# A change to a kernel

A Trainium2 kernel in raw Bass. Each change is traced through the code before it is run; then its result is given, and at the end why.

## The inputs

From the reference program:

~~~python
kernel_name = 'mk_seq_postln_d1_jaxref_r4_5f08f1'
~~~

The reference program's inputs, by name, type and shape:

~~~text
L0_attn_x: float32 [2, 2048, 256]
L0_attn_w_in: float32 [256, 1288]
L0_attn_conv_w: float32 [768, 4]
L0_attn_conv_b: float32 [768]
L0_attn_dt_bias: float32 [8]
L0_attn_a_log: float32 [8]
L0_attn_d_skip: float32 [8]
L0_attn_norm_w: float32 [512]
L0_attn_w_out: float32 [512, 256]
L0_attn_w_fc: float32 [256, 1024]
L0_attn_w_proj: float32 [1024, 256]
L0_ffn_w1_w: float32 [1024, 256]
L0_ffn_w1_s: float32 [1024]
L0_ffn_w2_w: float32 [1024, 256]
L0_ffn_w2_s: float32 [1024]
L0_ffn_h1_w: float32 [1024, 1024]
L0_ffn_h1_s: float32 [1024]
L0_ffn_h2_w: float32 [1024, 1024]
L0_ffn_h2_s: float32 [1024]
L0_ffn_w3_w: float32 [256, 1024]
L0_ffn_w3_s: float32 [256]
~~~

## The kernel

This version passes the check below. Parts that the changes do not touch are left out, as marked.

~~~python
from contextlib import ExitStack
import concourse.bass as bass
from concourse import mybir
F32 = mybir.dt.float32
F32R = mybir.dt.float32r
I32 = mybir.dt.int32
BF16 = mybir.dt.bfloat16
U16 = mybir.dt.uint16
ALU = mybir.AluOpType
ACT = mybir.ActivationFunctionType
AX = mybir.AxisListType
P = 128
TILE = 512
CH = TILE // P
D = 256
KD = D // P
INNER = 512
KI = INNER // P
HEADS = 8
HDIM = INNER // HEADS
CONV = INNER + 2 * P
MC = CONV // P
TAPS = 4
HALO = TAPS - 1
PROJ = 2 * INNER + 2 * P + HEADS
HID = 4 * D
KH = HID // P
EPS_OUT = 1.1920929e-07
# ... lines 29 to 34 stand in the diff
    order = ["xt0", "gb0", "gb1", "xt1"]
    order += ["fc3", "fc4", "fc5"] * mlp
    order += ["xt2", "gb2", "xt3"]
# ... lines 38 to 54 left out
HEAD = orders([f"xbc{m}" for m in CONV_ORDER] + [f"z{c}" for c in range(CH)], ["dtv"])
# ... lines 56 to 60 left out
ACT_BANKS, DVE_BANKS = 2, 3
# ... lines 62 to 72 left out
    def act(self, name):
        return self.base[0] + self.orders[0].index(name)
# ... lines 75 to 82 left out
def ge(eng, s, value):
    if not (isinstance(value, int) and value <= 0):
        eng.wait_ge(s, value)
def post_ln_block(nc, x, x_t, w_in, conv_w, conv_b, dt_bias, a_log, d_skip, norm_w, w_out, w_fc, w_proj,
# ... lines 87 to 99 left out
    with ctx:
        def sb(name, shape, dt=F32, into=ctx):
            return into.enter_context(nc.sbuf_tensor(name, shape, dt))
        def sem(name):
            return ctx.enter_context(nc.semaphore(name))
        class Steps:
# ... lines 106 to 113 left out
            def link(self, ins):
                self.wait(self.mark(ins))
# ... lines 116 to 131 left out
        banks = [ctx.enter_context(nc.psum_tensor(f"bank{i}", [P, 512], F32)) for i in range(8)]
        pj_banks = banks[6:8]
        t_bank = lambda i: banks[B_ACT_BANKS + i % B_DVE_BANKS]
        def turn(pe, t):
            pe.wait_ge(s_x1i, 16 * t + 16)
            for k in range(KD):
                pe.wait_ge(s_td, NBD * t + k + 1)
                for c in range(CH):
                    last = pe.transpose(t_bank(k)[:, c * P:(c + 1) * P], x_in[:, c, k * P:(k + 1) * P], ident[:])
                last.then_inc(s_ti, 1)
# ... lines 142 to 150 left out
        def sum_x1(dve, t):
# ... lines 152 to 155 left out
            for c in range(CH):
                nc.vector.scalar_tensor_tensor(
                    out=x1[:, c, :], in0=pj_banks[c // 2][:, (c % 2) * D:(c % 2 + 1) * D],
                    scalar=r2h[:, c:c + 1], in1=xh[:, c, :], op0=ALU.mult, op1=ALU.add).then_inc(s_pjd, 1)
# ... lines 160 to 164 left out
        def x1_rstd(pool, t):
            pool.wait_ge(s_mv, t + 1)
            nc.gpsimd.tensor_tensor(rsv[:], mv[:, 1, :], eps[:, 3:4].broadcast_to([P, CH]), ALU.pow).then_inc(s_rsv, 1)
        def scale_x1(dve, t):
            dve.wait_ge(s_rsv, t + 1)
            for c in range(CH):
                nc.vector.tensor_scalar(x1[:, c, :], x1[:, c, :], mv[:, 0, c:c + 1], rsv[:, c:c + 1],
                                        ALU.subtract, ALU.mult).then_inc(s_x1, 1)
# ... lines 173 to 176 left out
                               .rearrange("(c p f) -> p c f", p=P, f=D))
        raw = nc.dram_tensor("ffn_raw", (P, FFN_WORDS), F32, kind="Internal").ap()
        rs_dram = nc.dram_tensor("x_rstd_row", (1, TILE), F32, kind="Internal").ap()
# ... lines 180 to 186 stand in the diff
        w_in_hi, w_in_lo = sb("w_in_hi", [P, KD, PROJ], F32R), sb("w_in_lo", [P, KD, PROJ], F32R)
        w1_sb, w2_sb = (w[:].rearrange("p k n -> p (k n)")[:, 0:KD * HID].rearrange("p (k n) -> p k n", k=KD)
                        for w in (w_in_hi, w_in_lo))
        x_in = sb("x_in", [P, CH, D])
        xnT_hi, xnT_lo = sb("xnT_hi", [P, KD, TILE], F32R), sb("xnT_lo", [P, KD, TILE], F32R)
        x1T_hi, x1T_lo = xnT_hi, xnT_lo
        stat = sb("stat", [P, 9, CH])
        ssx, lnx, rsx, ssy, lny, rsy, ssh, lnh, r2h = (stat[:, i, :] for i in range(9))
        bn, mv, rsv = sb("bn", [P, CH, 6]), sb("mv", [P, 3, CH]), sb("rsv", [P, CH])
        x1 = sb("x1", [P, CH, D])
        chk_xh = sb("chk_xh", [P, PART + CH * D])
        chk = chk_xh[:, 0:PART]
        xh = chk_xh[:, PART:].rearrange("p (c n) -> p c n", c=CH)
        scale = sb("scale", [P, 4, KH])
        s_params = sem("params_loaded")
        s_masks = sem("masks_ready")
# ... lines 203 to 238 left out
        a_ctx = ctx.enter_context(ExitStack())
        A = lambda name, shape, dt=F32: sb(name, shape, dt, a_ctx)
        tri_le = A("tri_le", [P, P])
# ... lines 242 to 247 stand in the diff
        w_fc_hi, w_fc_lo = A("w_fc_hi", [P, KD, HID], F32R), A("w_fc_lo", [P, KD, HID], F32R)
        w_pj_hi, w_pj_lo = A("w_pj_hi", [P, KH, D], F32R), A("w_pj_lo", [P, KH, D], F32R)
        conv_w_sb, conv_b_sb = A("conv_w_sb", [P, MC, TAPS]), A("conv_b_sb", [P, MC])
        dt_bias_b, neg_a, dskip_b = A("dt_bias_b", [P, HEADS]), A("neg_a", [P, HEADS]), A("dskip_b", [P, HEADS])
        norm_w_sb, a_log_b = A("norm_w_sb", [P, KI]), A("a_log_b", [P, HEADS])
        x_res = A("x_res", [P, CH, D])
        junk = A("junk", [P, INNER])
        xT = A("xT", [P, KD, TILE])
        x_rstd = A("x_rstd", [P, TILE])
        xp = A("xp", [P, MC, HALO + TILE])
        xc = A("xc", [P, MC, TILE])
        z_s = A("z_s", [P, CH, INNER])
        w_dt = A("w_dt", [P, KD, 2 * HEADS], F32R)
        sm = A("sm", [P, 8, CH * HEADS])
        v_dt, ab_dt, e_dt, ln_dt, c_dt, r_dt, l_dt, dt = (sm[:, i, :] for i in range(8))
        a4 = A("a4", [P, 4, CH * HEADS])
        a = a4[:, 0, :]
        dec = A("dec", [P, 3, CH * HEADS])
        cum_l, cum_s = A("cum_l", [P, P], F32R), A("cum_s", [P, P], F32R)
# ... lines 267 to 273 stand in the diff
        yT_hi, yT_lo = A("yT_hi", [P, KI, P], F32R), A("yT_lo", [P, KI, P], F32R)
        h = A("h", [P, CH, D])
        hT = A("hT", [P, 2, KD, TILE], F32R)
        hT_hi, hT_lo = hT[:, 0], hT[:, 1]
        MB = 3
        m_fc = A("m_fc", [P, 2, TILE])
        m = A("m", [P, 2, MB, TILE], F32R)
        m_hi, m_lo = m[:, 0], m[:, 1]
        st_bank = banks[5]
# ... lines 283 to 287 left out
        XBC, Z = slice(INNER, PROJ), slice(0, INNER)
# ... lines 289 to 300 left out
        s_EG = sem("decayed_scores_ready")
        s_ai = sem("act_item_ready")
        s_ad = sem("act_item_drained")
        s_di = sem("dve_item_ready")
# ... lines 305 to 313 stand in the diff
        s_xc = sem("xc_ready")
        s_halo = sem("halo_kept")
        s_start = sem("halo_and_state_cleared")
        s_own = sem("own_masks_ready")
# ... lines 318 to 324 stand in the diff
        s_si = sem("state_item_ready")
        s_sup = sem("state_updated")
        s_y = sem("y_ready")
# ... lines 328 to 332 left out
        s_cum = sem("sums_to_chunk_middle_ready")
        s_chk = sem("ffn_piece_loaded")
        s_raw = sem("ffn_piece_stored")
        s_sum = sem("low_bits_summed")
        s_as = sem("act_step")
        s_ds = sem("dve_step")
# ... lines 339 to 345 stand in the diff
                def load_x(t, at):
                    ge(sp, s_rsx, t)
                    src = x.rearrange("n f -> (n f)")[bass.ds(at, TILE * D)].rearrange("(p c f) -> p c f", c=CH, f=D)
                    sp.dma_start(x_in[:], src).then_inc(s_x, 16)
                def load_xT(t, at):
                    ge(sp, s_xnl, t)
                    sp.dma_start(xT[:], x_t[:, bass.ds(at, TILE)].rearrange("(k p) n -> p k n", p=P)).then_inc(s_xT, 16)
                def spread_rstd(t):
# ... lines 354 to 357 left out
                    ge(sp, s_xn, t)
                    sp.dma_start(x_rstd[:], row.partition_broadcast(P)).then_inc(s_rsl, 16)
                def load_residual(t, at):
                    ge(sp, s_xh, t)
                    sp.dma_start(x_res[:], rows(x, at)).then_inc(s_xres, 16)
                def load_half(n, at):
                    ge(sp, s_sum, n)
# ... lines 365 to 433 left out
            def _(pe):
# ... lines 435 to 438 left out
                def act_item(w, name):
                    pe.wait_ge(s_ad, w.act(name) + 1)
# ... lines 441 to 446 left out
                def xbc(w, t, m):
                    b = act_item(w, f"xbc{m}")
                    if f"xbc{m}" == FIRST_XBC:
                        pe.wait_ge(s_xnl, t + 1)
                    cols = slice(INNER + m * P, INNER + (m + 1) * P)
                    for k in range(KD):
                        last = three(b[:], w_in_hi[:, k, cols], w_in_lo[:, k, cols],
                                     xnT_hi[:, k, :], xnT_lo[:, k, :], k == 0, k == KD - 1)
                    last.then_inc(s_ai, 1)
                def dt_rows(w, t):
                    b = dve_item(w, "dtv")
                    pe.wait_ge(s_xnl, t + 1)
                    for c in range(CH):
                        tok, o = slice(c * P, (c + 1) * P), b[:, c * 2 * HEADS:(c + 1) * 2 * HEADS]
                        for k in range(KD):
                            pe.matmul(o, xnT_hi[:, k, tok], w_dt[:, k, :], start=c == 0 and k == 0, stop=False,
                                      skip_group_check=True)
                            last = pe.matmul(o[:, 0:HEADS], xnT_lo[:, k, tok], w_dt[:, k, 0:HEADS], start=False,
                                             stop=c == CH - 1 and k == KD - 1, skip_group_check=True)
                    last.then_inc(s_di, 1)
                def z_rows(w, c):
                    b = act_item(w, f"z{c}")
                    tok = slice(c * P, (c + 1) * P)
                    for k in range(KD):
                        last = three(b[:], xnT_hi[:, k, tok], xnT_lo[:, k, tok],
                                     w_in_hi[:, k, 0:INNER], w_in_lo[:, k, 0:INNER], k == 0, k == KD - 1)
                    last.then_inc(s_ai, 1)
                def turn_x(w, i, c):
                    tok = slice(c * P, (c + 1) * P)
                    b = act_item(w, f"xt{c}")
                    pe.wait_ge(s_xc, MC * i + MC - 1)
                    for m in range(KI):
                        last = pe.transpose(b[:, m * P:(m + 1) * P], xc[:, m, tok], ident[:])
                    last.then_inc(s_ai, 1)
                def turn_b(w, i, c):
                    tok = slice(c * P, (c + 1) * P)
                    b = act_item(w, f"gb{c}")
                    pe.wait_ge(s_xc, MC * i + MC)
                    pe.transpose(b[:, P:2 * P], xc[:, KI, tok], ident[:])
                    pe.matmul(b[:, 0:P], xc[:, KI, tok], xc[:, KI + 1, tok], start=True, stop=True,
                              skip_group_check=True).then_inc(s_ai, 1)
                def exponents(w, i, c, n):
                    b = dve_item(w, f"{('dlo', 'dhi')[n]}{c}")
                    if c == 0 and n == 0:
                        pe.wait_ge(s_dop, 2 * i + 2)
                    src = to_l[:, n * 4:n * 4 + 4, :].rearrange("p h l -> p (h l)")
# ... lines 493 to 504 stand in the diff
                    pe.wait_ge(s_sup, CH * i + c + 1)
                    pe.matmul(b[:], xc[:, KI + 1, tok], S[:, c % 2, :], start=True, stop=True).then_inc(s_di, 1)
# ... lines 507 to 516 stand in the diff
                    if c == 0:
                        pe.wait_ge(s_dec, i + 1)
                    pe.matmul(st_bank[:], GB[:, c % 2, P:2 * P], ud[:, c % 2, :], start=True, stop=True).then_inc(s_si, 1)
                def turn_y(w, i, c):
                    b = dve_item(w, f"yT{c}")
                    pe.wait_ge(s_y, CH * i + c + 1)
                    for k in range(KI):
                        last = pe.transpose(b[:, k * P:(k + 1) * P], y[:, c % 2, k * P:(k + 1) * P], ident[:])
                    last.then_inc(s_di, 1)
                def out_rows(w, i, c):
                    b = dve_item(w, f"wo{c}")
                    dve_drained(w, f"yT{c}")
                    for k in range(KI):
                        last = three(b[:, 0:D], yT_hi[:, k, :], yT_lo[:, k, :],
                                     w_out_hi[:, k, :], w_out_lo[:, k, :], k == 0, k == KI - 1)
                    last.then_inc(s_di, 1)
                def turn_h(w, k):
# ... lines 534 to 536 left out
                    for c in range(CH):
                        last = pe.transpose(b[:, c * P:(c + 1) * P], h[:, c, k * P:(k + 1) * P], ident[:])
                    last.then_inc(s_di, 1)
                def fc(w, j, turned=None):
# ... lines 541 to 544 left out
                    for k in range(KD):
                        last = three(b[:], w_fc_hi[:, k, cols], w_fc_lo[:, k, cols],
                                     hT_hi[:, k, :], hT_lo[:, k, :], k == 0, k == KD - 1)
                    last.then_inc(s_ai, 1)
                def proj(i, j):
# ... lines 550 to 552 left out
                    for c in range(CH):
                        tok = slice(c * P, (c + 1) * P)
                        o = pj_banks[c // 2][:, (c % 2) * D:(c % 2 + 1) * D]
                        last = three(o, m_hi[:, j % MB, tok], m_lo[:, j % MB, tok], w_pj_hi[:, j, :],
                                     w_pj_lo[:, j, :], j == 0 and c % 2 == 0, j == KH - 1)
                    last.then_inc(s_pj, 1)
# ... lines 559 to 651 left out
                pe.wait_ge(s_masks, MASKS)
# ... lines 653 to 676 left out
                pe.matmul(banks[2][0:1, 0:2], low_all[:], ones[:, 0:2], start=True, stop=True).then_inc(s_flagp, 1)
# ... lines 678 to 683 left out
            def _(act):
                LOG_EXP = "natural_log_exp_and_others"
                act.sem_inc(s_ad, ACT_BANKS)
# ... lines 687 to 694 left out
                def x_rms(step, t, halves=False):
                    act.wait_ge(s_xh0 if halves else s_x, 16 * t + 16)
                    for c in range(CH):
                        if halves and c == CH // 2:
                            act.wait_ge(s_x, 16)
                        step.link(nc.scalar.activation(junk[:, 0:D], x_in[:, c, :], ACT.Square,
                                                       accum_out=ssx[:, c:c + 1]))
                    step.link(nc.scalar.activation(lnx, ssx, ACT.Ln, scale=1.0 / D, bias=eps[:, 0:1]))
                    ge(act, s_rsd, 16 * t - 16)
                    nc.scalar.activation(rsx, lnx, ACT.Exp, scale=-0.5).then_inc(s_rsx, 1)
# ... lines 705 to 707 left out
                def xbc(w, t, m):
                    b = item(w, f"xbc{m}")
                    if m == CONV_ORDER[0]:
                        ge(act, s_halo, t)
                    nc.scalar.activation(xp[:, m, HALO:], b[:], ACT.Copy)
                    nc.scalar.activation(xc[:, m, :], b[:], ACT.Copy,
                                         scale=conv_w_sb[:, m, TAPS - 1:TAPS]).then_inc(s_ad, 1)
                def softplus(step, w):
                    act.wait_ge(s_dd, w.dve("dtv") + 1 + DVE_BANKS)
# ... lines 717 to 722 stand in the diff
                        ge(act, s_y, CH * t)
                    nc.scalar.activation(z_s[:, c, :], b[:], ACT.Silu).then_inc(s_ad, 1)
                def conv_silu(t, n):
                    m = CONV_ORDER[n]
                    act.wait_ge(s_cv, MC * t + n + 1)
                    nc.scalar.activation(xc[:, m, :], xc[:, m, :], ACT.Silu,
                                         bias=conv_b_sb[:, m:m + 1]).then_inc(s_xc, 1)
# ... lines 730 to 735 stand in the diff
                    ge(act, s_si, CH * i + c - 1)
                    ge(act, s_EG, CH * i + c - 1)
                    nc.scalar.activation(GB[:, c % 2, :], b[:, 0:2 * P], ACT.Copy).then_inc(s_ad, 1)
                def decays(w, i, c):
                    act.wait_ge(s_dd, w.dve(f"dhi{c}") + 1 + DVE_BANKS)
                    e = E[:, c % 2, :, :].rearrange("p h l -> p (h l)")
# ... lines 742 to 749 stand in the diff
                    for dst, r in ((cum_l, slice(0, P // 2)), (cum_s, slice(P // 2, P))):
                        nc.scalar.activation(dst[r, :], st_bank[r, 0:P], ACT.Copy).then_inc(s_chi, 1)
                def gate_rms(step, w, i, c):
                    act.wait_ge(s_y, CH * i + c + 1)
                    step.link(nc.scalar.activation(junk[:], y[:, c % 2, :], ACT.Square,
                                                   accum_out=ssy[:, c:c + 1]))
                    step.link(nc.scalar.activation(lny[:, c:c + 1], ssy[:, c:c + 1], ACT.Ln,
                                                   scale=1.0 / INNER, bias=eps[:, 1:2]))
                    nc.scalar.activation(rsy[:, c:c + 1], lny[:, c:c + 1], ACT.Exp, scale=-0.5).then_inc(s_rsy, 1)
# ... lines 759 to 768 left out
                def h_rms(t, before):
# ... lines 770 to 776 left out
                    nc.scalar.activation(r2h, lnh, ACT.Exp, scale=-1.0).then_inc(s_r2h, 1)
                    assert step.n == H_STEPS
                def fc(w, t, j):
# ... lines 780 to 784 left out
                    nc.scalar.activation(m_fc[:, j % 2, :], b[:], ACT.Relu).then_inc(s_ad, 1)
                def fc_square(w, t, j):
                    m = m_fc[:, j % 2, :]
                    act.wait_ge(s_ad, w.act(f"fc{j}") + 1 + ACT_BANKS)
# ... lines 789 to 795 left out
                def iteration(w, i, before, more):
# ... lines 797 to 844 left out
                    if more:
                        xbc(w, i + 1, 4)
                    gate_rms(step, w, i, 1)
                    if more:
                        xbc(w, i + 1, 3)
# ... lines 850 to 856 left out
                        fc(w, i - 1, 7)
                    if more:
                        xbc(w, i + 1, 2)
# ... lines 860 to 865 stand in the diff
                        z_silu(w, i + 1, 2)
                    if mlp:
# ... lines 868 to 893 left out
                act.wait_ge(s_masks, MASKS)
                x_rms(step, 0, halves=True)
                act.wait_ge(s_stage[0], 16)
                nc.scalar.activation(w_dt[:, :, 0:HEADS], w_in_st[:, :, PROJ - HEADS:], ACT.Copy).then_inc(s_wdt, 1)
                for k, (ready, done) in enumerate(((s_xn0, s_xnh0), (s_xn, s_xnh))):
# ... lines 899 to 902 left out
                nc.scalar.activation(neg_a[:], a_log_b[:], ACT.Exp).then_inc(s_nega, 1)
                act.wait_ge(s_wz, 16)
                nc.scalar.activation(w_in_hi[:, :, Z], w_in_st[:, :, Z], ACT.Copy).then_inc(s_whi, 1)
# ... lines 906 to 913 stand in the diff
                conv_silu(0, 0)
                conv_silu(0, 1)
# ... lines 916 to 935 left out
                        h_rms(TILES - 1, w_last)
            @block.gpsimd
# ... lines 938 to 944 stand in the diff
                pool.affine_select(out=ident[:], in_=ident[:], compare_op=ALU.not_equal, fill=1.0, base=0,
                                   pattern=[[-1, P]], channel_multiplier=1).then_inc(s_masks, 1)
                pool.affine_select(out=tri_le[:], in_=ones[:], compare_op=ALU.is_ge, fill=0.0, base=0,
                                   pattern=[[1, P]], channel_multiplier=-1).then_inc(s_masks, 1)
                pool.affine_select(out=tri_gt[:], in_=ones[:], compare_op=ALU.is_gt, fill=0.0, base=0,
                                   pattern=[[-1, P]], channel_multiplier=1).then_inc(s_masks, 1)
# ... lines 951 to 957 stand in the diff
                heads = lambda ap: ap.rearrange("p (h d) -> p h d", h=HEADS)
                def decay_operands(w, t):
                    pool.wait_ge(s_clo, 2 * t + 2)
                    pool.wait_ge(s_di, w.dve(f"dhi{CH - 1}") + 1)
                    nc.gpsimd.tensor_tensor(
                        to_l[:], cum_l[:].bitcast(F32).unsqueeze(1).broadcast_to([P, HEADS, P]),
                        own_head[:].unsqueeze(2).broadcast_to([P, HEADS, P]), ALU.mult).then_inc(s_dop, 1)
                    nc.gpsimd.tensor_tensor(
                        from_s[:], cum_s[:].bitcast(F32).unsqueeze(1).broadcast_to([P, CH, P]),
                        own_chunk[:].unsqueeze(2).broadcast_to([P, CH, P]), ALU.mult).then_inc(s_dop, 1)
                def m_lo_part(t, j):
# ... lines 969 to 987 stand in the diff
                    if c >= 2:
                        pool.wait_ge(s_rsy, CH * i + c - 1)
                        pool.wait_ge(s_di, w.dve(f"yT{c - 2}") + 1)
                    nc.gpsimd.tensor_tensor(heads(y[:, c % 2, :]), heads(xt[:, c % 2, :]), bc(dskip_b[:]),
                                            ALU.mult).then_inc(s_skip, 1)
                def decay_state(i, c):
# ... lines 994 to 1018 stand in the diff
                    decay_state(i, 2)
                    make_skip(w, i, 2)
# ... lines 1021 to 1025 left out
                    make_ud(w, i, 3)
# ... lines 1027 to 1043 left out
            def _(dve):
                dve.sem_inc(s_dd, DVE_BANKS)
                dve.sem_inc(s_td, B_DVE_BANKS)
                dve.sem_inc(s_sup, 1)
                dve.sem_inc(s_pjd, 1)
# ... lines 1049 to 1055 stand in the diff
                    dve.wait_ge(s_di, w.dve(name) + 1)
                    return banks[w.dve_bank(name)]
                def lo_part(w, name, hi, lo):
# ... lines 1059 to 1061 left out
                def norm_x(t):
                    dve.wait_ge(s_xT, 16 * t + 16)
                    dve.wait_ge(s_rsl, 16 * t)
                    nc.vector.tensor_tensor(xT[:], xT[:], x_rstd[:].unsqueeze(1).broadcast_to([P, KD, TILE]),
                                            ALU.mult).then_inc(s_xn, 1)
# ... lines 1067 to 1070 left out
                def tap(step, w, t, m, n):
                    if n == 0:
                        dve.wait_ge(s_ad, w.act(f"xbc{m}") + 1 + ACT_BANKS)
                    else:
                        step.wait(taps[m])
                    ins = nc.vector.scalar_tensor_tensor(out=xc[:, m, :], in0=xp[:, m, n:n + TILE],
                                                         scalar=conv_w_sb[:, m, n:n + 1], in1=xc[:, m, :],
                                                         op0=ALU.mult, op1=ALU.add)
                    if n == TAPS - 2:
# ... lines 1080 to 1082 left out
                def bias_dt(w, t):
                    b = item(w, "dtv")[:, 0:CH * 2 * HEADS].rearrange("p (c n) -> p c n", c=CH)
                    nc.vector.tensor_tensor(chunks(v_dt), b[:, :, HEADS:], per_chunk(dt_bias_b[:]),
                                            ALU.add).then_inc(s_vdt, 1)
                    dve.wait_ge(s_vdt, t + 1)
# ... lines 1088 to 1099 stand in the diff
                                            ALU.mult).then_inc(s_a, 1)
                def sums_lo(t):
                    dve.wait_ge(s_chi, 2 * t + 2)
                    for n, dst in enumerate((cum_l, cum_s)):
                        r = slice(n * 64 + 32, n * 64 + 64)
                        nc.vector.tensor_tensor(dst[r, :], st_bank[r, 0:P], dst[r, :].bitcast(F32),
                                                ALU.subtract).then_inc(s_clo, 1)
                def halo(t):
                    dve.wait_ge(s_cv, MC * t + MC)
                    k = keep[:, bass.ds(t, 1)].unsqueeze(2).broadcast_to([P, MC, HALO])
                    nc.vector.tensor_tensor(xp[:, :, 0:HALO].bitcast(I32), xp[:, :, TILE:].bitcast(I32), k,
                                            ALU.bitwise_and).then_inc(s_halo, 1)
                def mask_exponents(w, c):
                    for n, name in enumerate(("dlo", "dhi")):
                        b = item(w, f"{name}{c}")
                        nc.vector.tensor_tensor(E[:, c % 2, n * 4:n * 4 + 4, :], b[:].rearrange("p (h l) -> p h l", l=P),
                                                never[:].unsqueeze(1).broadcast_to([P, 4, P]), ALU.min).then_inc(s_dd, 1)
                def scores(w, i, c):
                    dve.wait_ge(s_E, CH * i + c + 1)
                    dve.wait_ge(s_ad, w.act(f"gb{c}") + 1 + ACT_BANKS)
                    e = E[:, c % 2, :, :]
                    nc.vector.tensor_tensor(e, e, GB[:, c % 2, 0:P].unsqueeze(1).broadcast_to([P, HEADS, P]),
                                            ALU.mult).then_inc(s_EG, 1)
                def y_off(w, i, c):
                    b = item(w, f"yoff{c}")
                    if c == 0:
                        dve.wait_ge(s_dec, i + 1)
                    ge(dve, s_y, CH * i + c)
                    nc.vector.tensor_tensor(heads(tmp[:]), heads(b[:]),
                                            dec[:, 0, c * HEADS:(c + 1) * HEADS].unsqueeze(2).broadcast_to([P, HEADS, HDIM]),
                                            ALU.mult).then_inc(s_dd, 1)
                def y_diag(step, w, i, c):
# ... lines 1132 to 1136 left out
                    nc.vector.tensor_tensor(tmp[:], tmp[:], yc, ALU.add).then_inc(s_dd, 1)
                def state(step, i, c):
                    dve.wait_ge(s_si, CH * i + c + 1)
                    dve.wait_ge(s_sdec, CH * i + c + 1)
                    o = S[:, 1 - c % 2, :]
                    ins = nc.vector.tensor_tensor(o, o, st_bank[:], ALU.add)
# ... lines 1143 to 1149 left out
                def gate(w, i, c):
                    dve.wait_ge(s_dd, w.dve(f"ydiag{c}") + 1 + DVE_BANKS)
                    nc.vector.tensor_tensor(y[:, c % 2, :], tmp[:], z_s[:, c, :], ALU.mult).then_inc(s_y, 1)
                def yT(w, c):
                    lo_part(w, f"yT{c}", flat3(yT_hi), flat3(yT_lo))
                def add_out(w, i, c):
# ... lines 1156 to 1160 left out
                    nc.vector.scalar_tensor_tensor(out=h[:, c, :], in0=b[:, 0:D], scalar=rsy[:, c:c + 1],
                                                   in1=x_res[:, c, :], op0=ALU.mult, op1=ALU.add).then_inc(s_dd, 1)
# ... lines 1163 to 1169 left out
                def x_plus_h(t, w):
                    dve.wait_ge(s_pjd, CH * t + 1)
                    dve.wait_ge(s_dd, w.dve(f"wo{CH - 1}") + 1 + DVE_BANKS)
                    nc.vector.tensor_tensor(xh, x_res[:], h[:], ALU.add).then_inc(s_xh, 1)
# ... lines 1174 to 1270 left out
                dve.wait_ge(s_masks, MASKS)
                nc.vector.reduce_sum(own_head[:], ident[:].rearrange("p (j h) -> p h j", h=HEADS),
                                     AX.X).then_inc(s_own, 1)
                nc.vector.tensor_reduce(own_chunk[:], ident[:].rearrange("p (r c h) -> p c r h", c=CH, h=HEADS),
                                        AX.XY, ALU.add).then_inc(s_own, 1)
# ... lines 1276 to 1279 left out
                for c in range(CH):
                    nc.vector.tensor_scalar(y[:].rearrange("p b n -> p (b n)")[:, c * P:(c + 1) * P], ident[:],
                                            rsx[:, c:c + 1], None, ALU.mult).then_inc(s_diag, 1)
# ... lines 1283 to 1287 left out
                for k, done in enumerate((s_xn0, s_xn)):
                    nc.vector.tensor_tensor(xT[:, k, :], xT[:, k, :], pj_banks[0][:], ALU.mult).then_inc(done, 1)
# ... lines 1290 to 1302 left out
                nc.vector.tensor_scalar(neg_a[:], neg_a[:], -1.0, None, ALU.mult).then_inc(s_nega, 1)
# ... lines 1304 to 1310 left out
                for k in range(KI):
                    part = st[:, k * D:(k + 1) * D]
                    nc.vector.tensor_scalar(part, part, norm_w_sb[:, k:k + 1], None, ALU.mult).then_inc(s_nw, 1)
# ... lines 1314 to 1326 left out
                nc.vector.tensor_tensor(to_l[:], cum_l[:].bitcast(F32).unsqueeze(1).broadcast_to([P, HEADS, P]),
                                        own_head[:].unsqueeze(2).broadcast_to([P, HEADS, P]), ALU.mult).then_inc(s_dop, 1)
                nc.vector.tensor_tensor(from_s[:], cum_s[:].bitcast(F32).unsqueeze(1).broadcast_to([P, CH, P]),
                                        own_chunk[:].unsqueeze(2).broadcast_to([P, CH, P]), ALU.mult).then_inc(s_dop, 1)
# ... lines 1331 to 1384 left out
        with nc.Block() as block:
# ... lines 1386 to 1415 left out
            def _(pe):
# ... lines 1417 to 1422 left out
                def tile(i, exact, more, first):
                    def two(o, w, hi, lo, first, last, rows_out=False):
                        for n, v in enumerate((lo, hi)):
                            ww, vv = (w, v) if exact else (w.bitcast(F32), v.bitcast(F32))
                            a_, b_ = (vv, ww) if rows_out else (ww, vv)
                            ins = pe.matmul(o, a_, b_, start=first and n == 0, stop=last and n == 1,
                                            skip_group_check=True)
                        return ins
                    pe.wait_ge(s_td, NBD * i + KD + B_DVE_BANKS)
                    for j in range(KH):
                        cols = slice(j * P, (j + 1) * P)
                        for w, b, s in ((w1_sb, act_item(i, j), s_gi), (w2_sb, dve_item(i, j), s_ti)):
                            for k in range(KD):
                                last = two(b[:], w[:, k, cols], x1T_hi[:, k, :], x1T_lo[:, k, :], k == 0, k == KD - 1)
                            last.then_inc(s, 1)
                    def channel(layer, w, hi, lo, j):
                        b = act_item(i, layer * KH + j)
                        cols = slice(j * P, (j + 1) * P)
                        for k in range(KH):
                            if j == 0:
                                pe.wait_ge(s_split, 3 * KH * i + (layer - 1) * KH + k + 1)
                            last = two(b[:], w[:, k, cols], hi[:, k, :], lo[:, k, :], k == 0, k == KH - 1)
                        last.then_inc(s_gi, 1)
                    def out_rows(j, chunks=range(CH)):
# ... lines 1447 to 1449 left out
                        for c in chunks:
                            tok = slice(c * P, (c + 1) * P)
                            last = two(acc[c // 2][:, (c % 2) * D:(c % 2 + 1) * D], w3_sb[:, j, :], hA_hi[:, j, tok],
                                       hA_lo[:, j, tok], j == 0 and c % 2 == 0, j == KH - 1, rows_out=True)
                        last.then_inc(s_acc, 1)
# ... lines 1455 to 1524 left out
            def _(dve):
# ... lines 1526 to 1529 left out
                def tile(i, more, first):
                    def lo(n, hi, lo):
                        nc.vector.tensor_tensor(lo, full[:, n % FULL, :], hi.bitcast(F32), ALU.subtract).then_inc(s_split, 1)
                    def gated(j):
# ... lines 1534 to 1537 left out
                        nc.vector.scalar_tensor_tensor(out=full[:, j % FULL, :], in0=t_bank(KD + j)[:],
                                                       scalar=scale[:, 1, j:j + 1], in1=gate[:, j % 2, :],
                                                       op0=ALU.mult, op1=ALU.mult).then_inc(s_td, 1)
# ... lines 1541 to 1566 left out
                def finish_last(i):
                    step = Steps(dve, s_bstep, B_STEPS * i)
                    dve.wait_ge(s_store, 16 * i + 1)
                    for n in range(2):
# ... lines 1571 to 1573 left out
                        nc.vector.tensor_tensor(o, acc[n][:].rearrange("p (c n) -> p c n", c=2),
                                                s3_b[:].unsqueeze(1).broadcast_to([P, 2, D]), ALU.mult).then_inc(s_accd, 1)
# ... lines 1576 to 1582 left out
                    for c in range(CH):
                        nc.vector.tensor_scalar(o_sb[:, c, :], o_sb[:, c, :], mv_b[:, 0, c:c + 1], rsv_b[:, c:c + 1],
                                                ALU.subtract, ALU.mult).then_inc(s_o, 1)
                def finish(i, more):
# ... lines 1587 to 1589 left out
                    for n in range(2):
                        nc.vector.tensor_tensor(o_sb[:, 2 * n:2 * n + 2, :], acc[n][:].rearrange("p (c n) -> p c n", c=2),
                                                s3_b[:].unsqueeze(1).broadcast_to([P, 2, D]), ALU.mult).then_inc(s_accd, 1)
# ... lines 1593 to 1602 left out
                    for c in range(CH):
                        nc.vector.tensor_scalar(o_sb[:, c, :], o_sb[:, c, :], mv_b[:, 0, c:c + 1], rsv_b[:, c:c + 1],
                                                ALU.subtract, ALU.mult).then_inc(s_o, 1)
# ... lines 1606 to 1650 left out
~~~

## The check

Each version is built for the chip and then run in the instruction-level simulator with its race detector on. The run must end, and the outputs must be finite and agree with the reference within bounds. A version can fail by a data race, a semaphore race, a deadlock, NaN or inf, wrong values, a read of memory that it has not written, or a refusal by the build. The simulator fills memory that was never written with NaN and refuses most reads of bytes that still belong to an earlier tile.

## Change 1, to the kernel above

~~~diff
--- before.py
+++ after.py
@@ -29,6 +29,7 @@
 EPS_GATE = 1e-05
 EPS_LN = 1e-05
 FAR = 1e30
+TINY = 1e-37
 CONV_ORDER = (4, 0, 1, 2, 3, 5)
 TURN_XN = CH - 2
 def act_items(mlp, more):
@@ -180,7 +181,7 @@
         mlp_raw = nc.dram_tensor("mlp_raw", (2, P, KD * HID), F32, kind="Internal").ap()
         x1_dram = nc.dram_tensor("x1_rows", (N, D), F32, kind="Internal").ap()
         ident, ones = sb("ident", [P, P]), sb("ones", [P, P])
-        eps = sb("eps", [P, 4])
+        eps = sb("eps", [P, 5])
         lowsum = sb("lowsum", [P, TILES * HALVES])
         low_all = sb("low_all", [P, 1])
         inexact = sb("inexact", [1, 2])
@@ -242,6 +243,8 @@
         tri_gt = A("tri_gt", [P, P])
         tri_mid = A("tri_mid", [P, P])
         never = A("never", [P, P])
+        neg_ident = A("neg_ident", [P, P])
+        ln4 = A("ln4", [P, 4, CH * HEADS])
         own_head, own_chunk = A("own_head", [P, HEADS]), A("own_chunk", [P, CH])
         keep = A("keep", [P, TILES], I32)
         w_out_hi, w_out_lo = A("w_out_hi", [P, KI, D], F32R), A("w_out_lo", [P, KI, D], F32R)
@@ -267,7 +270,7 @@
         to_l, from_s = A("to_l", [P, HEADS, P], F32R), A("from_s", [P, CH, P], F32R)
         E = A("E", [P, 2, HEADS, P])
         GB = A("GB", [P, 2, 2 * P])
-        xt, u, ud, y = (A(n, [P, 2, INNER]) for n in ("xt", "u", "ud", "y"))
+        xt, ud, y = (A(n, [P, 2, INNER]) for n in ("xt", "ud", "y"))
         S = A("S", [P, 2, INNER])
         tmp = A("tmp", [P, INNER])
         half = tmp[:, 0:P]
@@ -305,9 +308,10 @@
         s_dd = sem("dve_item_drained")
         s_hi = sem("activation_hi_ready")
         s_dtl = sem("dt_log_ready")
+        s_dt = sem("dt_ready")
+        s_ldt = sem("log_of_dt_ready")
         s_a = sem("a_ready")
         s_dec = sem("chunk_decays_ready")
-        s_tot = sem("chunk_totals_ready")
         s_vdt = sem("dt_bias_step")
         s_wdt = sem("dt_weights_ready")
         s_cv = sem("conv_ready")
@@ -318,7 +322,6 @@
         s_chi = sem("sum_hi_ready")
         s_clo = sem("sum_lo_ready")
         s_dop = sem("decay_operands_ready")
-        s_u = sem("u_ready")
         s_ud = sem("u_decayed")
         s_skip = sem("skip_ready")
         s_sdec = sem("state_decayed")
@@ -339,7 +342,7 @@
         M_FREED = [max(n for n in range(KH) if n % MB == j) + 1 - KH for j in range(MB)]
         def m_split(eng, t, j):
             eng.wait_ge((s_ml, s_mld)[j % 2], KH // 2 * t + j // 2 + 1)
-        MASKS = 14
+        MASKS = 17
         with nc.Block() as block:
             @block.sync
             def _(sp):
@@ -493,12 +496,16 @@
                     pe.matmul(b[:], from_s[:, c, :], src, start=True, stop=True).then_inc(s_di, 1)
                 def sums(t):
                     pe.wait_ge(s_a, t + 1)
+                    pe.wait_ge(s_ldt, t + 1)
                     pe.wait_ge(s_sup, CH * t + 1)
-                    pe.matmul(st_bank[:, 0:P], a4[:].rearrange("p r n -> p (r n)"), tri_mid[:], start=True, stop=True)
-                    for n, tri in enumerate((tri_le, tri_gt)):
-                        last = pe.matmul(st_bank[:, P + n * CH * HEADS:P + (n + 1) * CH * HEADS], tri[:], a, start=True,
-                                         stop=True)
-                    last.then_inc(s_cum, 1)
+                    mm = lambda o, a_, b_, start, stop: pe.matmul(o, a_, b_, start=start, stop=stop, skip_group_check=True)
+                    mm(st_bank[:, 0:P], a4[:].rearrange("p r n -> p (r n)"), tri_mid[:], True, False)
+                    mm(st_bank[:, 0:P], ln4[:].rearrange("p r n -> p (r n)"), neg_ident[:], False, True)
+                    col = lambda n: st_bank[:, P + n * CH * HEADS:P + (n + 1) * CH * HEADS]
+                    mm(col(0), tri_le[:], a, False, True)
+                    mm(col(1), tri_gt[:], a, False, False)
+                    mm(col(1), ident[:], ln4[:, 2, :], False, True)
+                    mm(col(2), ones[:], a, False, True).then_inc(s_cum, 1)
                 def y_off(w, i, c):
                     tok = slice(c * P, (c + 1) * P)
                     b = dve_item(w, f"yoff{c}")
@@ -507,10 +514,10 @@
                 def y_diag(w, i, c):
                     b = dve_item(w, f"ydiag{c}")
                     pe.wait_ge(s_EG, CH * i + c + 1)
-                    pe.wait_ge(s_u, CH * i + c + 1)
+                    pe.wait_ge(s_ad, w.act(f"xt{c}") + 1 + ACT_BANKS)
                     for n in range(HEADS):
                         hs = slice(n * HDIM, (n + 1) * HDIM)
-                        last = pe.matmul(b[:, hs], E[:, c % 2, n, :], u[:, c % 2, hs], start=True, stop=True)
+                        last = pe.matmul(b[:, hs], E[:, c % 2, n, :], xt[:, c % 2, hs], start=True, stop=True)
                     last.then_inc(s_di, 1)
                 def state(w, i, c):
                     pe.wait_ge(s_ud, CH * i + c + 1)
@@ -717,6 +724,11 @@
                     step.link(nc.scalar.activation(ab_dt, v_dt, ACT.Abs))
                     step.link(nc.scalar.activation(e_dt, ab_dt, ACT.Exp, scale=-1.0))
                     nc.scalar.activation(ln_dt, e_dt, ACT.Ln, bias=eps[:, 2:3]).then_inc(s_dtl, 1)
+                def log_of_dt(t):
+                    act.wait_ge(s_dt, t + 1)
+                    ge(act, s_cum, t)
+                    nc.scalar.activation(ln4[:, 2:4, :], dt.unsqueeze(1).broadcast_to([P, 2, CH * HEADS]), ACT.Ln,
+                                         bias=eps[:, 4:5]).then_inc(s_ldt, 1)
                 def z_silu(w, t, c):
                     b = item(w, f"z{c}")
                     if c == 0:
@@ -730,6 +742,7 @@
                 def rows(w, i, c):
                     b = item(w, f"xt{c}")
                     ge(act, s_skip, CH * i + c - 1)
+                    ge(act, s_si, CH * i + c - 1)
                     nc.scalar.activation(xt[:, c % 2, :], b[:], ACT.Copy).then_inc(s_ad, 1)
                 def scores(w, i, c):
                     b = item(w, f"gb{c}")
@@ -742,8 +755,8 @@
                     nc.scalar.activation(e, e, ACT.Exp).then_inc(s_E, 1)
                 def chunk_decays(i):
                     act.wait_ge(s_clo, 2 * i + 2)
-                    nc.scalar.activation(dec[:, 0:2, :].rearrange("p n c -> p (n c)"),
-                                         st_bank[:, P:P + 2 * CH * HEADS], ACT.Exp).then_inc(s_dec, 1)
+                    nc.scalar.activation(dec[:].rearrange("p n c -> p (n c)"),
+                                         st_bank[:, P:P + 3 * CH * HEADS], ACT.Exp).then_inc(s_dec, 1)
                 def sums_hi(t):
                     act.wait_ge(s_cum, t + 1)
                     ge(act, s_dop, 2 * t)
@@ -860,6 +873,7 @@
                     gate_rms(step, w, i, 3)
                     yT(w, 3)
                     if more:
+                        log_of_dt(i + 1)
                         conv_silu(i + 1, 0)
                         xbc(w, i + 1, 5)
                         conv_silu(i + 1, 1)
@@ -906,8 +920,10 @@
                 w = w_head
                 act.wait_ge(s_wlo, 1)
                 softplus(step, w)
-                for m in CONV_ORDER[:3]:
+                for m in CONV_ORDER[:2]:
                     xbc(w, 0, m)
+                log_of_dt(0)
+                xbc(w, 0, CONV_ORDER[2])
                 sums_hi(0)
                 for m in CONV_ORDER[3:]:
                     xbc(w, 0, m)
@@ -938,7 +954,7 @@
             def _(pool):
                 pool.memset(ident[:], 0.0).then_inc(s_masks, 1)
                 pool.memset(ones[:], 1.0).then_inc(s_masks, 1)
-                for n, v in enumerate((EPS_OUT, EPS_GATE, 1.0, -0.5)):
+                for n, v in enumerate((EPS_OUT, EPS_GATE, 1.0, -0.5, TINY)):
                     pool.memset(eps[:, n:n + 1], v).then_inc(s_masks, 1)
                 pool.memset(S[:, 0, :], 0.0).then_inc(s_masks, 1)
                 pool.wait_ge(s_masks, 2)
@@ -951,7 +967,9 @@
                 pool.affine_select(out=half, in_=ones[:], compare_op=ALU.is_ge, fill=0.0, base=P // 2 - 1,
                                    pattern=[[0, P]], channel_multiplier=-1).then_inc(s_masks, 1)
                 pool.memset(rsv[:], 0.0).then_inc(s_masks, 1)
-                pool.wait_ge(s_masks, MASKS - 2)
+                pool.memset(ln4[:, 0:2, :], 0.0).then_inc(s_masks, 1)
+                pool.wait_ge(s_masks, MASKS - 3)
+                nc.gpsimd.tensor_scalar(neg_ident[:], ident[:], -1.0, None, ALU.mult).then_inc(s_masks, 1)
                 nc.gpsimd.tensor_scalar(never[:], tri_le[:], -1.0, FAR, ALU.add, ALU.mult).then_inc(s_masks, 1)
                 nc.gpsimd.tensor_tensor(tri_mid[:], tri_le[:], half, ALU.subtract).then_inc(s_masks, 1)
                 bc = lambda ap: ap.unsqueeze(2).broadcast_to([P, HEADS, HDIM])
@@ -969,19 +987,12 @@
                     pool.wait_ge(s_mh, KH * t + j + 1)
                     nc.gpsimd.tensor_tensor(m_lo[:, j % MB, :], m_fc[:, j % 2, :], m_hi[:, j % MB, :].bitcast(F32),
                                             ALU.subtract).then_inc(s_ml, 1)
-                def chunk_totals(i):
-                    pool.wait_ge(s_dec, i + 1)
-                    nc.gpsimd.tensor_tensor(dec[:, 2, :], dec[:, 0, :], dec[:, 1, :], ALU.mult).then_inc(s_tot, 1)
-                def make_u(w, i, c):
+                def make_ud(w, i, c):
                     pool.wait_ge(s_ad, w.act(f"xt{c}") + 1 + ACT_BANKS)
                     ge(pool, s_si, CH * i + c - 1)
-                    nc.gpsimd.tensor_tensor(heads(u[:, c % 2, :]), heads(xt[:, c % 2, :]),
-                                            bc(dt[:, c * HEADS:(c + 1) * HEADS]), ALU.mult).then_inc(s_u, 1)
-                def make_ud(w, i, c):
-                    pool.wait_ge(s_u, CH * i + c + 1)
                     if c == 0:
                         pool.wait_ge(s_dec, i + 1)
-                    nc.gpsimd.tensor_tensor(heads(ud[:, c % 2, :]), heads(u[:, c % 2, :]),
+                    nc.gpsimd.tensor_tensor(heads(ud[:, c % 2, :]), heads(xt[:, c % 2, :]),
                                             bc(dec[:, 1, c * HEADS:(c + 1) * HEADS]), ALU.mult).then_inc(s_ud, 1)
                 def make_skip(w, i, c):
                     pool.wait_ge(s_ad, w.act(f"xt{c}") + 1 + ACT_BANKS)
@@ -994,25 +1005,20 @@
                     b, o = c % 2, 1 - c % 2
                     pool.wait_ge(s_sup, CH * i + c + 1)
                     if c == 0:
-                        pool.wait_ge(s_tot, i + 1)
+                        pool.wait_ge(s_dec, i + 1)
                     nc.gpsimd.tensor_tensor(heads(S[:, o, :]), heads(S[:, b, :]),
                                             bc(dec[:, 2, c * HEADS:(c + 1) * HEADS]), ALU.mult).then_inc(s_sdec, 1)
                 def iteration(w, i, mlp, more, norm):
                     make_skip(w, i, 0)
-                    make_u(w, i, 0)
-                    chunk_totals(i)
                     if mlp:
                         m_lo_part(i - 1, 2)
                     make_ud(w, i, 0)
                     decay_state(i, 0)
-                    make_u(w, i, 1)
                     make_skip(w, i, 1)
                     make_ud(w, i, 1)
                     decay_state(i, 1)
                     if norm:
                         x1_rstd(pool, i - 2)
-                    make_u(w, i, 2)
-                    make_u(w, i, 3)
                     make_ud(w, i, 2)
                     if not mlp:
                         split_lo(2)
@@ -1049,7 +1055,7 @@
                 heads = lambda ap: ap.rearrange("p (h d) -> p h d", h=HEADS)
                 per_chunk = lambda ap: ap.unsqueeze(1).broadcast_to([P, CH, HEADS])
                 chunks = lambda ap: ap.rearrange("p (c h) -> p c h", c=CH)
-                F_STEPS = HEAD_STEPS = MC * (TAPS - 2) + 4
+                F_STEPS = HEAD_STEPS = MC * (TAPS - 2) + 3
                 taps = {}
                 CM_STEPS = CH + 1
                 def item(w, name):
@@ -1088,12 +1094,13 @@
                     nc.vector.tensor_tensor(chunks(v_dt), b[:, :, 0:HEADS], chunks(v_dt), ALU.add).then_inc(s_dd, 1)
                 def dt_and_a(step, t):
                     dve.wait_ge(s_dtl, t + 1)
-                    ge(dve, s_u, CH * t)
+                    ge(dve, s_ldt, t)
                     step.link(nc.vector.tensor_scalar(c_dt, e_dt, 1.0, -1.0, ALU.add, ALU.add))
                     step.link(nc.vector.tensor_tensor(r_dt, e_dt, c_dt, ALU.subtract))
                     step.link(nc.vector.tensor_tensor(l_dt, ln_dt, r_dt, ALU.add))
-                    step.link(nc.vector.scalar_tensor_tensor(out=dt, in0=v_dt, scalar=0.0, in1=l_dt,
-                                                             op0=ALU.max, op1=ALU.add))
+                    nc.vector.scalar_tensor_tensor(out=dt, in0=v_dt, scalar=0.0, in1=l_dt,
+                                                   op0=ALU.max, op1=ALU.add).then_inc(s_dt, 1)
+                    dve.wait_ge(s_dt, t + 1)
                     nc.vector.tensor_tensor(a4[:].rearrange("p r (c h) -> p r c h", c=CH),
                                             chunks(dt).unsqueeze(1).broadcast_to([P, 4, CH, HEADS]),
                                             neg_a[:].unsqueeze(1).unsqueeze(1).broadcast_to([P, 4, CH, HEADS]),
~~~

### Trace

1. The hunks in order.
- Constant `TINY`; `eps` widened to 5 columns.
- New SBUF `neg_ident` [128,128] and `ln4` [128,4,32]; `u` removed.
- Semaphores `s_dt`, `s_ldt` added; `s_tot`, `s_u` removed; `MASKS` 14 to 17.
- PE `sums`: six matmuls into `st_bank`, only the first with start.
- PE `y_diag`: reads `xt` for `u`, waits on `s_ad`.
- ACT: `log_of_dt` added; `rows` gains an `s_si` wait; `chunk_decays` writes all of `dec`; calls placed in head and iteration.
- Pool: mask setup; `chunk_totals` and `make_u` removed; `make_ud` reads `xt`; `decay_state` waits `s_dec`.
- DVE: `dt_and_a` signals `s_dt`, waits `s_ldt`; step count 4 to 3.

2. Mask count. Old: two memsets, four eps, S, two selects into tri, one into ident, one into `half`, `rsv` = 12, then `never` and `tri_mid` = 14. New: eps gives five and `ln4` one, so 14 before the wait, `MASKS - 3` = 14, and three more make 17. `neg_ident` reads `ident` after that wait, and PE and ACT wait for 17. The zero rows `ln4[:, 0:2]` are therefore written before `sums` reads them. Closed.

3. Space and step count. `u` frees 4096 bytes a partition; the additions take 512 + 512 + 4. `dt_and_a` now links three steps instead of four, and the constant drops by one. Closed.

4. PSUM flags in `sums`. The first matmul has 128 stationary columns and start, so by the Trainium skill's PSUM page it clears the written bits of the whole bank in all four quadrants. The second adds onto columns 0:128. `col(0)` (128:160), `col(1)` (160:192) and `col(2)` (192:224) find clear bits and overwrite; the `ident` matmul then adds to `col(1)`. Only one start is issued, so no open group loses its bits. Closed.

5. Algebra of the sums. Rows 64:128 of `st_bank[:, 0:P]` lose ln dt of each source token; rows 2 and 3 of `ln4` serve the hi and lo copies alike, as `sums_lo` subtracts rows 96:128. Subtracting in the source sum adds ln dt to the exponent. `col(1)` is the sum after s plus ln dt, so `dec[:,1]` carries dt. `col(2)` with `ones` is the total on every partition, equal to the old product of `dec[:,0]` and `dec[:,1]`. The state path agrees.

6. Life of `ln4` and `dt`. `log_of_dt(t)` waits `s_dt >= t+1` and `s_cum >= t`, so the previous `sums` has finished reading. `dt_and_a(t)` waits `s_ldt >= t` before overwriting `dt`; the DVE reader of `dt` is covered by the `step.link` waits that stand before the overwrite. The bias column is written with the masks; 1e-37 is a normal fp32 number. Closed.

7. Does removing the `s_u` wait uncover `a4`? The DVE runs `sums_lo(t)` with `s_chi >= 2t+2`, ACT's `sums_hi(t)` waits `s_cum >= t+1`, and that follows the read of `a4`. The order of DVE calls is left out, but `y_off` on DVE also waits `s_dec >= i+1`, later in the same chain. No printed line shows an opening.

8. Reuse of `xt`. For c = 2, `rows` waits `s_skip >= 4i+1` and `s_si >= 4i+1`. The state matmul of c = 0 waits for `ud` of c = 0, so the pool's read of `xt` is over. PE's read in `y_diag` 0 is covered as `u` was, by the transpose dependency, provided here by the item wait. For c = 0 the count is 4i-1, state 2 of the earlier tile. The slot is safe by the old argument.

9. Life of `dec`. `sums(i+1)` waits `s_sup >= 4(i+1)+1`, so all states of tile i are summed, which needs `s_sdec` and `s_si` of chunk 3. `chunk_decays(i+1)` follows through `s_cum`, `s_chi`, `s_clo`. `sums_lo` finishes reading the bank before ACT reads it, and state 0 waits `s_dec`. No bank conflict.

10. Deadlock. `log_of_dt(0)` stands after two `xbc` items and needs DVE to have done `dt_and_a(0)`; `sums(0)` then waits for it. In the iteration it stands before `xbc(5)`. The DVE and PE call orders are left out, so these cycles are neither shown nor excluded. `rows(3)` needing `s_si >= 4i+2` is similar: state 1 needs `ud` 1, which needs `xt1` and `s_dec`, not `xt3`.

11. The mask of the exponents. `mask_exponents` is not changed: `E = min(b, never)`, where `never = (tri_le - 1) * 1e30`, which is 0 on allowed pairs and -1e30 on the others. Before the change an allowed exponent was a sum of `a = dt * neg_a`, and `neg_a` is minus an exponential, so it was never above 0 except by rounding; the minimum with 0 lost nothing.

12. Is that still true? The exponent is now the decay sum plus ln dt of the source. On the diagonal l = s it is ln dt itself. With dt = 0.5 the value is -0.69 and survives. With dt = 1.5 it is +0.405 and is cut to 0, so `E` is 1 instead of 1.5, and `y_diag` multiplies `xt` by it. Nearby pairs with ln dt above the decay are cut as well. `dt` is `max(v,0) + log1p(exp(-|v|))`, above 1 wherever v exceeds 0.541. No line limits `dt` to 1.

13. Is the loss repaired elsewhere? `ud` takes its dt through `dec[:,1]`, which has no minimum, so only the within-chunk part is cut. `make_skip` uses `xt` and `dskip_b` only. `y_diag` reads `xt` without dt. The clamped factor therefore reaches `tmp`, `y` and the output as a finite error. Whether it occurs depends on `dt_bias` and the weights drawn, which are left out.

14. Weighing. Counts, PSUM flags, buffer reuse and the state path close on printed lines. The remaining printed fault is the unchanged `ALU.min` against 0 on an exponent that may now be positive, certain wherever a head and token have dt above 1. The hi/lo splits throughout suggest that the bounds are tight. If the drawn dt all lie below 1 the version passes; the forecast leans to wrong values.

Verdict before the run: it gives wrong values (chance of passing: 48 in 100).

### Result

The version failed with a data race.

~~~text
RaceCondition: Single-core race (core 0)
READ(GB) without proper synchronization with prior op WRITE(GB) which is Activation instruction #729, but this READ is only synchronized with Activation instructions through #728.
Prior Instruction I-3287 : ACT Activation wait:S[decayed_scores_ready]>=29 out=[dt.float32@GB_set:[[512, 128], [1, 256]]] in=[dt.float32@bank1_set:[[512, 128], [1, 256]], 0, 1, 0] func=ActivationFunctionType.Copy  update:S[act_item_drained]++1
Current Instruction I-1945 :  PE Matmult wait:S[u_decayed]>=31 out=[dt.float32@bank5_set:[[512, 128], [1, 512]]] in=[dt.float32@ud_set:[[1024, 128], [1, 512]], dt.float32@GB_set+128:[[512, 128], [1, 128]]] start_tensor_calc=True stop_tensor_calc=True tile_size=(128, 128) tile_position=(0, 0)  update:S[state_item_ready]++1
~~~

## Trying a fix

PE's `state` for i = 7, c = 2 waits `s_ud >= 31` and reads `GB`, but the wait proves Activation only through #728. Activation's #729 is `scores` for gb2, with its `s_EG >= 29`. The printed item order is xt2, gb2, xt3. Formerly `make_u` 3, which waited for xt3, stood before `make_ud` 2 on Pool, so `s_ud` also covered gb2; removing it exposed the read, since `make_ud` 2 waits only for xt2. `state` must wait for gb{c} itself. A Pool wait would cover it too, but Pool does not read `GB`. Separately, steps 11 and 12 show that `never` cuts positive ln dt; this finite error would come after the race, so the allowed ceiling becomes `FAR` and the forbidden one stays `-FAR`.

~~~diff
--- before.py
+++ after.py
@@ -522,4 +522,5 @@
                 def state(w, i, c):
                     pe.wait_ge(s_ud, CH * i + c + 1)
+                    pe.wait_ge(s_ad, w.act(f"gb{c}") + 1 + ACT_BANKS)
                     if c == 0:
                         pe.wait_ge(s_dec, i + 1)
@@ -971,5 +972,5 @@
                 pool.wait_ge(s_masks, MASKS - 3)
                 nc.gpsimd.tensor_scalar(neg_ident[:], ident[:], -1.0, None, ALU.mult).then_inc(s_masks, 1)
-                nc.gpsimd.tensor_scalar(never[:], tri_le[:], -1.0, FAR, ALU.add, ALU.mult).then_inc(s_masks, 1)
+                nc.gpsimd.tensor_scalar(never[:], tri_le[:], -0.5, 2.0 * FAR, ALU.add, ALU.mult).then_inc(s_masks, 1)
                 nc.gpsimd.tensor_tensor(tri_mid[:], tri_le[:], half, ALU.subtract).then_inc(s_masks, 1)
                 bc = lambda ap: ap.unsqueeze(2).broadcast_to([P, HEADS, HDIM])
~~~

The `s_ad` count includes the completed copy into the `GB` slot, so the read is ordered for every chunk. `scores` waits only for chunk c - 2, so a cycle is unlikely while PE issues gb{c} before state c, as the data need. The new ceiling lets dt above 1 through and still masks forbidden pairs; no count or space changes. The remaining risk is another order that the removed Pool calls supplied, or rounding of the added logarithm. Chance of passing: 77 in 100.

The patched version passed the check.

The run confirms that the patched version passes the check, so the named race is gone; it was not run on a chip. The wait cures it and gives up only PE's freedom to start `state` before the gb copy. The `never` hunk was not tested alone, so its need is unproven. Two "only" claims are false: `make_ud` 2 also has `ge(pool, s_si, CH * i + c - 1)`, and `scores` also takes its bank through `item`, which waits for gb{c}. That no cycle arises was a guess at PE's left-out order.

## Why change 1 failed

A reader needs the completion of the instruction that produced its data, and `GB` is produced by ACT, not by Pool. Before the change a Pool wait made for chunk 3's `xt` protected the chunk 2 read by accident of queue order. The result on a chip can be wrong too: the Trainium skill's overview states that engines run unsynchronised except through semaphores, so the matmul can read chunk 0's old B in the same slot.

The trace in hindsight. No numbered step visits `GB`. Step 1 lists "`chunk_totals` and `make_u` removed", but no step lists the waits that left with those calls. Step 8 tested only `xt` and assumed that the old argument carried over; step 7 tested only `a4`. Asking what PE's `state` reads besides `ud` would have led to the gap.

Step 14's claim that buffer reuse and the state path close is therefore false. Its ranking was also wrong, since the race was met first. Its sentence that the version passes if the drawn dt all lie below 1 is false too, because the missing order on `GB` does not depend on the value of dt.

Steps 11 and 12 hold as arithmetic: the cap was 0, and the diagonal exponent, which is ln dt itself, is positive for dt above 1. The patched version does not have that cap: with `-0.5` and `2.0 * FAR` in `never`, allowed pairs get 1e30 and the others -1e30. Whether the drawn inputs would have failed under the old cap was not run.

To carry over. When a producer step is removed from a queue, list each wait that it performed, including those for later chunks, and find every reader on other engines that relied on it through a later signal of that queue. Here the lost wait guarded `GB`, a buffer that the removed step never touched.
